# First full version of the fused three-step residual convolution and linear-attention kernel: software-pipelined image pairs, hand-placed semaphores, split-precision matmuls

A Trainium2 kernel in raw Bass, reviewed for correctness before it was run.

## The reference

~~~python
import numpy as np
import jax
import jax.numpy as jnp
def _softmax(x, axis=-1):
    return jax.nn.softmax(x, axis=axis)
def _gelu(x):
    return jax.nn.gelu(x, approximate=True)
def _silu(x):
    return jax.nn.silu(x)
def _sigmoid(x):
    return jax.nn.sigmoid(x)
def _layernorm(x, axis=-1, eps=1e-05):
    m = jnp.mean(x, axis=axis, keepdims=True)
    v = jnp.var(x, axis=axis, keepdims=True)
    return (x - m) / jnp.sqrt(v + eps)
def _scatter_add(tgt, idx, src, axis=0):
    return tgt.at[idx].add(src)
def _segment_sum(src, seg, n):
    return jax.ops.segment_sum(src, seg, n)
kernel_name = 'mk_conv_seq_d2_conv_nchw128_r2_b4e403'
def setup_inputs(seed: int=0):
    np.random.seed(seed)
    _w = jnp.asarray
    def _rec_inputs():
        import jax
        import jax.numpy as jnp
        _gk = jax.random.key(seed)
        x = -0.000125 + 0.9999 * jax.random.normal(jax.random.fold_in(_gk, 1), (16, 64, 64, 64), jnp.float32)
        return x
    x = _rec_inputs()
    def _L0_conv_setup():
        import jax, jax.numpy as jnp
        import numpy as np
        from jax import lax
        H_STEP = 1.0 / 3.0
        N_STEPS = 3
        def _conv(x, w):
            return lax.conv_general_dilated(x, w, window_strides=(1, 1), padding='SAME', dimension_numbers=('NCHW', 'OIHW', 'NCHW'))
        key = jax.random.key(seed)
        ks = jax.random.split(key, 5)
        B, C, H, W = (16, 64, 64, 64)
        fan_in = C * 9
        return {'x': jax.random.normal(ks[0], (B, C, H, W), dtype=jnp.float32), 'w1': jax.random.normal(ks[1], (C, C, 3, 3), dtype=jnp.float32) * (2.0 / fan_in) ** 0.5, 'b1': jax.random.normal(ks[2], (C,), dtype=jnp.float32) * 0.01, 'w2': jax.random.normal(ks[3], (C, C, 3, 3), dtype=jnp.float32) * (2.0 / fan_in) ** 0.5, 'b2': jax.random.normal(ks[4], (C,), dtype=jnp.float32) * 0.01}
    _L0_conv_all = _L0_conv_setup()
    _L0_conv_in = {k: v for k, v in _L0_conv_all.items() if k in ('w1', 'b1', 'w2', 'b2')}
    del _L0_conv_all
    def _L1_conv_setup():
        import jax, jax.numpy as jnp
        import numpy as np
        MIDC = 64
        HEADS = 8
        HEADC = MIDC // HEADS
        EPS = 1e-05
        def _ln(t, w, b):
            m = t.mean(-1, keepdims=True)
            s = jnp.std(t, axis=-1, ddof=1, keepdims=True)
            return w * ((t - m) / (s + EPS)) + b
        key = jax.random.key(seed)
        ks = jax.random.split(key, 8)
        B, C, H, W = (8, MIDC, 128, 128)
        s = 1.0 / np.sqrt(C)
        x = jax.random.normal(ks[0], (B, C, H, W), dtype=jnp.float32)
        qkv_w = jax.random.normal(ks[1], (3 * C, C), dtype=jnp.float32) * s
        o1_w = jax.random.normal(ks[2], (C, C), dtype=jnp.float32) * s
        o2_w = jax.random.normal(ks[3], (C, C), dtype=jnp.float32) * s
        kln_w = 1.0 + 0.1 * jax.random.normal(ks[4], (HEADS, 1, HEADC), dtype=jnp.float32)
        kln_b = 0.1 * jax.random.normal(ks[5], (HEADS, 1, HEADC), dtype=jnp.float32)
        vln_w = 1.0 + 0.1 * jax.random.normal(ks[6], (HEADS, 1, HEADC), dtype=jnp.float32)
        vln_b = 0.1 * jax.random.normal(ks[7], (HEADS, 1, HEADC), dtype=jnp.float32)
        return {'x': x, 'qkv_w': qkv_w, 'o1_w': o1_w, 'o2_w': o2_w, 'kln_w': kln_w, 'kln_b': kln_b, 'vln_w': vln_w, 'vln_b': vln_b}
    _L1_conv_all = _L1_conv_setup()
    _L1_conv_in = {k: v for k, v in _L1_conv_all.items() if k in ('qkv_w', 'o1_w', 'o2_w', 'kln_w', 'kln_b', 'vln_w', 'vln_b')}
    del _L1_conv_all
    return {'x': x, 'L0_conv_w1': _L0_conv_in['w1'], 'L0_conv_b1': _L0_conv_in['b1'], 'L0_conv_w2': _L0_conv_in['w2'], 'L0_conv_b2': _L0_conv_in['b2'], 'L1_conv_qkv_w': _L1_conv_in['qkv_w'], 'L1_conv_o1_w': _L1_conv_in['o1_w'], 'L1_conv_o2_w': _L1_conv_in['o2_w'], 'L1_conv_kln_w': _L1_conv_in['kln_w'], 'L1_conv_kln_b': _L1_conv_in['kln_b'], 'L1_conv_vln_w': _L1_conv_in['vln_w'], 'L1_conv_vln_b': _L1_conv_in['vln_b']}
def reference(x, L0_conv_w1, L0_conv_b1, L0_conv_w2, L0_conv_b2, L1_conv_qkv_w, L1_conv_o1_w, L1_conv_o2_w, L1_conv_kln_w, L1_conv_kln_b, L1_conv_vln_w, L1_conv_vln_b):
    import jax
    import jax.numpy as jnp
    def _L0_conv_ref(x, w1, b1, w2, b2):
        import jax, jax.numpy as jnp
        import numpy as np
        from jax import lax
        H_STEP = 1.0 / 3.0
        N_STEPS = 3
        def _conv(x, w):
            return lax.conv_general_dilated(x, w, window_strides=(1, 1), padding='SAME', dimension_numbers=('NCHW', 'OIHW', 'NCHW'))
        for _ in range(N_STEPS):
            t = jax.nn.relu(_conv(x, w1) + b1[None, :, None, None])
            x = x + H_STEP * (_conv(t, w2) + b2[None, :, None, None])
        return jax.nn.relu(x)
    def _L1_conv_ref(x, qkv_w, o1_w, o2_w, kln_w, kln_b, vln_w, vln_b):
        import jax, jax.numpy as jnp
        import numpy as np
        MIDC = 64
        HEADS = 8
        HEADC = MIDC // HEADS
        EPS = 1e-05
        def _ln(t, w, b):
            m = t.mean(-1, keepdims=True)
            s = jnp.std(t, axis=-1, ddof=1, keepdims=True)
            return w * ((t - m) / (s + EPS)) + b
        B, C, H, W = x.shape
        hc = C // HEADS
        N = H * W
        qkv = jnp.einsum('oc,bchw->bhwo', qkv_w, x)
        qkv = qkv.reshape(B, N, HEADS, 3 * hc).transpose(0, 2, 1, 3)
        q, k, v = jnp.split(qkv, 3, axis=-1)
        k = _ln(k, kln_w, kln_b)
        v = _ln(v, vln_w, vln_b)
        kv = jnp.einsum('bhnd,bhne->bhde', k, v) / N
        o = jnp.einsum('bhnd,bhde->bhne', q, kv)
        o = o.transpose(0, 2, 1, 3).reshape(B, H, W, C).transpose(0, 3, 1, 2)
        ret = o + x
        u = jnp.einsum('oc,bchw->bohw', o1_w, ret)
        u = jax.nn.gelu(u, approximate=False)
        u = jnp.einsum('oc,bchw->bohw', o2_w, u) + x
        return jax.nn.gelu(u, approximate=False)
    def _gn(v, G=32, eps=1e-05):
        B_, C_, H_, W_ = v.shape
        g = v.reshape(B_, G, C_ // G, H_, W_)
        m = jnp.mean(g, axis=(2, 3, 4), keepdims=True)
        s = jnp.var(g, axis=(2, 3, 4), keepdims=True)
        return ((g - m) / jnp.sqrt(s + eps)).reshape(v.shape)
    def _ln_c(v, eps=1e-06):
        m = jnp.mean(v, axis=1, keepdims=True)
        s = jnp.var(v, axis=1, keepdims=True)
        return (v - m) / jnp.sqrt(s + eps)
    def _ln_t(v, eps=1e-05):
        m = jnp.mean(v, axis=-1, keepdims=True)
        s = jnp.var(v, axis=-1, keepdims=True)
        return (v - m) / jnp.sqrt(s + eps)
    def _to_tokens(v):
        B_, C_, H_, W_ = v.shape
        return v.reshape(B_, C_, H_ * W_).transpose(0, 2, 1)
    def _from_tokens(t, like):
        B_, C_, H_, W_ = like.shape
        return t.transpose(0, 2, 1).reshape(B_, C_, H_, W_)
    x = _L0_conv_ref(x, L0_conv_w1, L0_conv_b1, L0_conv_w2, L0_conv_b2)
    x = _L1_conv_ref(x, L1_conv_qkv_w, L1_conv_o1_w, L1_conv_o2_w, L1_conv_kln_w, L1_conv_kln_b, L1_conv_vln_w, L1_conv_vln_b)
    return x
_drawn_inputs = setup_inputs
def setup_inputs(seed=0):
    import zlib
    import numpy as np
    out = dict(_drawn_inputs(seed))
    spreads = {}
    factors = {'L0_conv_b1': 8.0, 'L0_conv_b2': 8.0}
    for name, (base, spread) in spreads.items():
        noise = np.random.default_rng([zlib.crc32(name.encode()), seed]).standard_normal(out[name].shape)
        drawn = base * np.exp(spread * noise) if base else spread * noise
        out[name] = jnp.asarray(drawn.astype(out[name].dtype))
    for name, factor in factors.items():
        out[name] = (out[name] * factor).astype(out[name].dtype)
    return out
~~~

## The kernel

A first version; none has passed the check yet.

The kernel keeps two images in SBUF at a time, two image rows per 128-partition group. It runs the three residual steps as 3x3 convolutions over a skewed row layout, so each output chunk needs six shifted products. Every operand of the convolutions, the k/v projection and the `up` and `down` products is split into a float32r high and low part, and three matmuls recover near-fp32 accuracy. While pair i is convolved, the attention block of pair i-1 is spread over the gaps between chunks by `SCHEDULE`. Its normalised k/v outer product, affine terms, query weights and `o1_w` are folded into one 64x64 matrix per image.

~~~python
import concourse.bass as bass
from concourse import mybir
from contextlib import ExitStack
F32 = mybir.dt.float32
F32R = mybir.dt.float32r
ALU = mybir.AluOpType
ACT = mybir.ActivationFunctionType
AX = mybir.AxisListType
IMAGES, CH, ROWS, COLS = 16, 64, 64, 64
P = 2 * CH
PAIRS = IMAGES // 2
GROUPS = ROWS // 2
SKEWED = GROUPS + 1
PIX = GROUPS * COLS
STEPS = 3
H_STEP = 1.0 / 3.0
K = 3
PADDED = COLS + 2
BANK = 512
HEADS, HD = 8, 8
KV = 2 * CH
LN_EPS = 1e-5
ONE = CH + 1
BLOCKS = PIX // P
PER_BANK = BANK // (2 * KV)
PROJ = BLOCKS // PER_BANK
PX_BANK = 2 * PER_BANK
TAILS = PIX // BANK
SIZES = ((7, 7, 7, 6, 6), (8, 8, 8, 8))
SLOTS = [(k, k % 2, (k // 2) % 2, k // 4) for k in range(4 * STEPS)]
CHUNKS = [(slot, img, conv, step, sum(SIZES[conv][:n]), size)
          for slot, img, conv, step in SLOTS for n, size in enumerate(SIZES[conv])]
NC = len(CHUNKS)
SLOT_END = [sum(c[0] <= slot for c in CHUNKS) for slot in range(len(SLOTS))]
CONV_BANKS = 3
RING = 4
assert NC % CONV_BANKS == 0
X_SPLIT = {46: (0, 0), 47: (0, 1), 48: (1, 0), 49: (1, 1)}
SCHEDULE = [[] for _ in range(NC)]
for _img, _at in ((0, 0), (1, 14)):
    for _b in range(PROJ):
        SCHEDULE[_at + _b].append(("project", _img, _b))
    SCHEDULE[_at + 8].append(("deviation", _img, 0))
    for _b in range(PROJ):
        SCHEDULE[_at + 9 + _b // 2].append(("normalise", _img, _b))
    for _b in range(PROJ):
        SCHEDULE[_at + 10 + _b // 2].append(("outer", _img, _b))
    for _k in range(4):
        SCHEDULE[_at + 14 + _k].append(("fold", _img, _k))
for _img, _at in ((0, 27), (1, 33)):
    for _c in range(TAILS):
        SCHEDULE[_at + _c].append(("up", _img, _c))
    for _c in range(TAILS):
        SCHEDULE[_at + 1 + _c].append(("down", _img, _c))
RING_USES = [s for gap in SCHEDULE for s in gap if s[0] in ("project", "up", "down")]
assert len(RING_USES) % RING == 0
def conv_attention_kernel(nc, x, w1, b1, w2, b2, qkv_w, o1_w, o2_w, kln_w, kln_b, vln_w, vln_b, out):
    x_v = x.rearrange("(i k) c (j p) w -> i k p c j w", k=2, p=2)
    out_v = out.rearrange("(i k) c (j p) w -> i k p c j w", k=2, p=2)
    ctx = ExitStack()
    with ctx:
        def sb(name, shape, dt=F32):
            return ctx.enter_context(nc.sbuf_tensor(name, shape, dt))
        def sem(name):
            return ctx.enter_context(nc.semaphore(name))
        def pair_of(name, shape, dt=F32):
            return [sb(f"{name}{k}", shape, dt) for k in range(2)]
        x_in = pair_of("x_in", [P, GROUPS, COLS])
        x_res = pair_of("x_res", [P, GROUPS, COLS])
        x_hi = pair_of("x_hi", [P, GROUPS + 2, PADDED], F32R)
        x_lo = pair_of("x_lo", [P, GROUPS + 2, PADDED], F32R)
        t_hi = pair_of("t_hi", [P, SKEWED, PADDED], F32R)
        t_lo = pair_of("t_lo", [P, SKEWED, PADDED], F32R)
        drain = [sb(f"drain{k}", [P, BANK]) for k in range(CONV_BANKS)]
        f = pair_of("f", [P, PIX])
        f_hi = pair_of("f_hi", [P, PIX], F32R)
        f_lo = pair_of("f_lo", [P, PIX], F32R)
        kv = sb("kv", [P, BLOCKS * 2 * 2, ONE])
        squares = pair_of("squares", [P, BANK])
        variance = sb("variance", [P, PROJ, BANK // HD])
        rstd = sb("rstd", [P, PROJ, BANK // HD])
        g = pair_of("g", [P, BANK])
        g_hi = pair_of("g_hi", [P, BANK], F32R)
        g_lo = pair_of("g_lo", [P, BANK], F32R)
        y = [sb(f"y{k}", [P, BANK]) for k in range(4)]
        w_hi = sb("w_hi", [P, 2 * 2 * K, P], F32R)
        w_lo = sb("w_lo", [P, 2 * 2 * K, P], F32R)
        kvw_hi = sb("kvw_hi", [P, 2 * KV], F32R)
        kvw_lo = sb("kvw_lo", [P, 2 * KV], F32R)
        gw_hi = sb("gw_hi", [P, P], F32R)
        gw_lo = sb("gw_lo", [P, P], F32R)
        o2_hi = sb("o2_hi", [P, P], F32R)
        o2_lo = sb("o2_lo", [P, P], F32R)
        b1_col = sb("b1_col", [P, 1])
        b2_col = sb("b2_col", [P, 1])
        b2_third = sb("b2_third", [P, 1])
        ident = sb("ident", [P, P])
        ident2 = sb("ident2", [CH, 2, CH])
        head_mask = sb("head_mask", [CH, HEADS, HD])
        k_affine = sb("k_affine", [ONE, CH])
        v_affine = sb("v_affine", [ONE, CH])
        ln_cols = sb("ln_cols", [CH, 2])
        q_w = sb("q_w", [CH, CH])
        o1_t = sb("o1_t", [CH, CH])
        outer_sb = sb("outer_sb", [ONE, ONE])
        half_affine = sb("half_affine", [ONE, CH])
        kv_head = sb("kv_head", [CH, CH])
        mix = sb("mix", [CH, 2, CH])
        w_raw = [f[k][0:CH, 0:CH * K * K] for k in range(2)]
        w_taps = [f[k][0:CH, 1024:1024 + K * (K + 2) * CH].rearrange("o (x s c) -> o x s c", x=K, s=K + 2)
                  for k in range(2)]
        kv_rows = squares[0][:, 0:CH]
        kv_rows2 = squares[0][:, 0:2 * CH].rearrange("o (r c) -> o r c", r=2)
        o_rows = squares[1][0:CH, 0:2 * CH].rearrange("o (r c) -> o r c", r=2)
        o1_rows = squares[1][0:CH, 2 * CH:3 * CH]
        kvw_sum = g[0][:, 0:KV // HD]
        kvw_mean = g[0][:, 64:64 + KV // HD]
        kvw_centred = g[1][:, 0:KV]
        banks = [ctx.enter_context(nc.psum_tensor(f"bank{k}", [P, BANK], F32)) for k in range(8)]
        conv_ps = banks[0:CONV_BANKS]
        ring_ps = banks[CONV_BANKS:CONV_BANKS + RING]
        small_ps = banks[7]
        outer_ps = small_ps[0:ONE, 0:ONE]
        half_ps = small_ps[0:ONE, 128:128 + CH]
        head_ps = small_ps[0:CH, 192:192 + CH]
        mix_ps = small_ps[0:CH, 256:256 + CH]
        gw_ps = small_ps[:, 320:320 + CH]
        weights_in = sem("weights_in")
        zeroed = sem("zeroed")
        consts_made = sem("consts_made")
        taps_ready = sem("taps_ready")
        transposed = sem("transposed")
        setup_step = sem("setup_step")
        setup_done = sem("setup_done")
        conv_ready = sem("conv_ready")
        drained = sem("drained")
        edge_cleared = sem("edge_cleared")
        residual_added = sem("residual_added")
        final_relu = sem("final_relu")
        hi_written = sem("hi_written")
        conv_out = sem("conv_out")
        x_loaded = [sem(f"x_loaded{k}") for k in range(2)]
        x_hi_split = sem("x_hi_split")
        x_split = sem("x_split")
        proj_ready = sem("proj_ready")
        proj_taken = sem("proj_taken")
        squares_summed = sem("squares_summed")
        std_ready = sem("std_ready")
        std_eps = sem("std_eps")
        rstd_ready = sem("rstd_ready")
        normalised = sem("normalised")
        small_ready = sem("small_ready")
        gw_hi_written = sem("gw_hi_written")
        small_taken = sem("small_taken")
        up_ready = sem("up_ready")
        gelu_done = sem("gelu_done")
        g_hi_written = sem("g_hi_written")
        g_split = sem("g_split")
        down_ready = sem("down_ready")
        down_added = sem("down_added")
        y_ready = sem("y_ready")
        stored = [sem(f"stored{k}") for k in range(4)]
        block = ctx.enter_context(nc.Block())
        WEIGHT_DMAS = 2 + 4 + 3 * HEADS + 3 + 4
        @block.sync
        def _(sp):
            for k in range(2):
                for p in range(2):
                    sp.dma_start(x_in[k][CH * p:CH * p + CH, :, :], x_v[0, k, p]).then_inc(x_loaded[k], 16)
            for k in range(4):
                sp.sem_inc(stored[k], 32)
            def load(i, k):
                sp.wait_ge(conv_out, i * NC + SLOT_END[2 + k])
                for p in range(2):
                    sp.dma_start(x_in[k][CH * p:CH * p + CH, :, :], x_v[i + 1, k, p]).then_inc(x_loaded[k], 16)
            def store(a, k, c):
                sp.wait_ge(y_ready, a * 2 * TAILS + k * TAILS + c + 1)
                for p in range(2):
                    sp.dma_start(out_v[a, k, p][:, c * 8:c * 8 + 8, :],
                                 y[c][CH * p:CH * p + CH, :].rearrange("c (j w) -> c j w", w=COLS)
                                 ).then_inc(stored[c], 16)
            def iteration(i, loads, stores):
                if loads:
                    load(i, 0)
                    load(i, 1)
                if stores:
                    for k in range(2):
                        for c in range(TAILS):
                            store(i - 1, k, c)
            iteration(0, True, False)
            with sp.Fori(1, PAIRS - 1) as i:
                iteration(i, True, True)
            iteration(PAIRS - 1, False, True)
            iteration(PAIRS, False, True)
            for k in range(4):
                sp.wait_ge(stored[k], 32 * (1 + IMAGES))
        @block.gpsimd
        def _(pool):
            nc.gpsimd.memset(ident[:, :], 0.0).then_inc(zeroed, 1)
            nc.gpsimd.memset(head_mask[:, :, :], 1.0 / (ROWS * COLS)).then_inc(zeroed, 1)
            pool.wait_ge(zeroed, 2)
            nc.gpsimd.affine_select(out=ident[:, :], in_=ident[:, :], compare_op=ALU.not_equal, fill=1.0,
                                    base=0, pattern=[[-1, P]], channel_multiplier=1).then_inc(consts_made, 1)
            nc.gpsimd.affine_select(out=head_mask[:, :, :], in_=head_mask[:, :, :], compare_op=ALU.is_ge, fill=0.0,
                                    base=0, pattern=[[-HD, HEADS], [0, HD]], channel_multiplier=1).then_inc(zeroed, 1)
            pool.wait_ge(zeroed, 3)
            nc.gpsimd.affine_select(out=head_mask[:, :, :], in_=head_mask[:, :, :], compare_op=ALU.is_ge, fill=0.0,
                                    base=HD - 1, pattern=[[HD, HEADS], [0, HD]], channel_multiplier=-1
                                    ).then_inc(consts_made, 1)
            for k in range(2):
                for t in (t_hi, t_lo):
                    nc.gpsimd.memset(t[k][:, :, :].bitcast(F32), 0.0).then_inc(consts_made, 1)
            nc.gpsimd.memset(kv[:, :, CH:ONE], 1.0).then_inc(consts_made, 1)
        @block.scalar
        def _(act):
            for k, w in enumerate((w1, w2)):
                act.dma_start(w_raw[k], w.rearrange("o c y x -> o (c y x)")).then_inc(weights_in, 16)
            for p in range(2):
                act.dma_start(b1_col[CH * p:CH * p + CH, :], b1.rearrange("(c a) -> c a", a=1)).then_inc(weights_in, 16)
                act.dma_start(b2_col[CH * p:CH * p + CH, :], b2.rearrange("(c a) -> c a", a=1)).then_inc(weights_in, 16)
            qkv_v = qkv_w.rearrange("(h t d) c -> h t d c", h=HEADS, t=3)
            for h in range(HEADS):
                for t, (rows, at) in enumerate(((q_w, 0), (kv_rows, 0), (kv_rows, CH))):
                    act.dma_start(rows[at + HD * h:at + HD * (h + 1), :], qkv_v[h, t]).then_inc(weights_in, 16)
            act.dma_start(o1_rows, o1_w).then_inc(weights_in, 16)
            for r in range(2):
                act.dma_start(o_rows[:, r, :], o2_w).then_inc(weights_in, 16)
            for k, (w, b, mat) in enumerate(((kln_w, kln_b, k_affine), (vln_w, vln_b, v_affine))):
                act.dma_start(ln_cols[:, k:k + 1], w.rearrange("h a d -> (h d) a")).then_inc(weights_in, 16)
                act.dma_start(mat[CH:ONE, :], b.rearrange("h a d -> a (h d)")).then_inc(weights_in, 16)
            act.wait_ge(setup_done, 1)
            def drain_conv(i, n):
                slot, img, conv, step, g0, size = CHUNKS[n]
                act.wait_ge(conv_ready, i * NC + n + 1)
                if not (isinstance(i, int) and i == 0 and n < CONV_BANKS):
                    act.wait_ge(conv_out, i * NC + n - CONV_BANKS + 1)
                to, at = drain[n % CONV_BANKS][:, 0:size * COLS], conv_ps[n % CONV_BANKS][:, 0:size * COLS]
                if conv == 0:
                    nc.scalar.activation(to, at, ACT.Relu, bias=b1_col[:, :]).then_inc(drained, 1)
                else:
                    nc.scalar.activation(to, at, ACT.Identity, bias=b2_third[:, :], scale=H_STEP).then_inc(drained, 1)
            ring = {s: r % RING for r, s in enumerate(RING_USES)}
            def attention(a, n):
                for s in SCHEDULE[n]:
                    kind, img, k = s
                    if kind == "project":
                        done = a * 2 * PROJ + img * PROJ + k
                        act.wait_ge(proj_ready, done + 1)
                        if img and k == 0:
                            act.wait_ge(small_ready, a * 10 + 1)
                        ps = ring_ps[ring[s]]
                        nc.scalar.activation(kv[:, 2 * PX_BANK * k:2 * PX_BANK * (k + 1), 0:CH],
                                             ps[:, :].rearrange("p (g c) -> p g c", c=CH), ACT.Copy)
                        if img or k >= 2:
                            act.wait_ge(squares_summed, done - 1)
                        nc.scalar.activation(squares[k % 2][:, :], ps[:, :], ACT.Square).then_inc(proj_taken, 1)
                    elif kind == "deviation":
                        act.wait_ge(squares_summed, a * 2 * PROJ + (img + 1) * PROJ)
                        nc.scalar.activation(rstd[:, :, :], variance[:, :, :], ACT.Sqrt,
                                             scale=1.0 / (HD - 1)).then_inc(std_ready, 1)
                    elif kind == "up":
                        done = a * 2 * TAILS + img * TAILS + k
                        act.wait_ge(up_ready, done + 1)
                        if img or k >= 2:
                            act.wait_ge(g_split, done - 1)
                        nc.scalar.activation(g[k % 2][:, :], ring_ps[ring[s]][:, :], ACT.Gelu).then_inc(gelu_done, 1)
                    elif kind == "down":
                        act.wait_ge(down_added, a * 2 * TAILS + img * TAILS + k + 1)
                        nc.scalar.activation(y[k][:, :], y[k][:, :], ACT.Gelu).then_inc(y_ready, 1)
            def iteration(i, convs, attends):
                for n in range(NC):
                    if convs:
                        drain_conv(i, n)
                    if attends:
                        attention(i - 1, n)
            iteration(0, True, False)
            with act.Fori(1, PAIRS - 1) as i:
                iteration(i, True, True)
            iteration(PAIRS - 1, True, True)
            iteration(PAIRS, False, True)
        @block.vector
        def _(dve):
            v = nc.vector
            steps = 0
            def link(instruction):
                nonlocal steps
                steps += 1
                instruction.then_inc(setup_step, 1)
                dve.wait_ge(setup_step, steps)
            for k in range(2):
                v.memset(x_hi[k][:, :, :].bitcast(F32), 0.0)
                v.memset(x_lo[k][:, :, :].bitcast(F32), 0.0)
            v.memset(kvw_hi[:, :].bitcast(F32), 0.0)
            v.memset(kvw_lo[:, :].bitcast(F32), 0.0)
            v.memset(gw_hi[:, :].bitcast(F32), 0.0)
            v.memset(gw_lo[:, :].bitcast(F32), 0.0)
            v.memset(o2_hi[:, :].bitcast(F32), 0.0)
            for k in range(2):
                v.memset(w_taps[k][:, :, 0, :], 0.0)
                v.memset(w_taps[k][:, :, K + 1, :], 0.0)
            link(v.memset(o2_lo[:, :].bitcast(F32), 0.0))
            dve.wait_ge(weights_in, 16 * WEIGHT_DMAS)
            for k in range(2):
                raw = w_raw[k].rearrange("o (c y x) -> o y x c", y=K, x=K)
                for r in range(K):
                    v.tensor_copy(w_taps[k][:, :, 1 + r, :], raw[:, r if k == 0 else K - 1 - r, :, :])
            link(v.tensor_copy(kv_rows2[:, 1, :], kv_rows2[:, 0, :]))
            v.tensor_scalar(b2_third[:, :], b2_col[:, :], H_STEP, None, ALU.mult)
            dve.wait_ge(consts_made, 2)
            v.tensor_copy(ident2[:, 0, :], ident[0:CH, 0:CH])
            v.tensor_copy(ident2[:, 1, :], ident[0:CH, 0:CH])
            v.tensor_scalar(k_affine[0:CH, :], ident[0:CH, 0:CH], ln_cols[:, 0:1], None, ALU.mult)
            v.tensor_scalar(v_affine[0:CH, :], ident[0:CH, 0:CH], ln_cols[:, 1:2], None, ALU.mult
                            ).then_inc(taps_ready, 1)
            def split_setup(hi, lo, value):
                link(v.tensor_copy(hi, value))
                v.tensor_tensor(lo, value, hi.bitcast(F32), ALU.subtract)
            dve.wait_ge(transposed, 1)
            for k in range(2):
                for xx in range(K):
                    for half in range(2):
                        at = (k * 2 + (half if k == 0 else 1 - half)) * K + xx
                        split_setup(w_hi[:, at, :], w_lo[:, at, :], banks[k * K + xx][:, half * P:half * P + P])
            heads = banks[6][:, 0:KV].rearrange("p (h d) -> p h d", d=HD)
            link(v.tensor_reduce(kvw_sum, heads, AX.X, ALU.add))
            link(v.tensor_scalar(kvw_mean, kvw_sum, 1.0 / HD, None, ALU.mult))
            link(v.tensor_tensor(kvw_centred.rearrange("p (h d) -> p h d", d=HD), heads,
                                 kvw_mean.rearrange("p (h a) -> p h a", a=1).broadcast_to([P, KV // HD, HD]),
                                 ALU.subtract))
            for p in range(2):
                rows = slice(CH * p, CH * p + CH)
                split_setup(kvw_hi[rows, KV * p:KV * p + KV], kvw_lo[rows, KV * p:KV * p + KV], kvw_centred[rows, :])
                split_setup(o2_hi[rows, CH * p:CH * p + CH], o2_lo[rows, CH * p:CH * p + CH], banks[7][rows, 0:CH])
            link(v.tensor_copy(o1_t[:, :], banks[7][0:CH, CH:2 * CH]))
            def split_x(i, k, half):
                groups = slice(16 * half, 16 * half + 16)
                inner = slice(16 * half + 1, 16 * half + 17)
                dve.wait_ge(x_loaded[k], 32 * (i + 1))
                v.tensor_copy(x_hi[k][:, inner, 1:COLS + 1], x_in[k][:, groups, :]).then_inc(x_hi_split, 1)
                dve.wait_ge(x_hi_split, i * 4 + 2 * k + half + 1)
                v.tensor_tensor(x_lo[k][:, inner, 1:COLS + 1], x_in[k][:, groups, :],
                                x_hi[k][:, inner, 1:COLS + 1].bitcast(F32), ALU.subtract).then_inc(x_split, 1)
            for k in range(2):
                for half in range(2):
                    split_x(0, k, half)
            dve.wait_ge(consts_made, 7)
            v.memset(kvw_sum, 0.0).then_inc(setup_done, 1)
            def take_conv(i, n):
                slot, img, conv, step, g0, size = CHUNKS[n]
                dve.wait_ge(drained, i * NC + n + 1)
                value = drain[n % CONV_BANKS][:, 0:size * COLS].rearrange("p (j w) -> p j w", w=COLS)
                if conv == 0:
                    hi, lo = (t[img][:, g0:g0 + size, 1:COLS + 1] for t in (t_hi, t_lo))
                    before = 2 * sum(c[2] == 0 for c in SLOTS[:slot])
                    c1_slots = 2 * sum(c[2] == 0 for c in SLOTS)
                    if g0 == 0:
                        v.memset(value[CH:P, 0, :], 0.0).then_inc(edge_cleared, 1)
                        dve.wait_ge(edge_cleared, i * c1_slots + before + 1)
                    if g0 + size == SKEWED:
                        v.memset(value[0:CH, size - 1, :], 0.0).then_inc(edge_cleared, 1)
                        dve.wait_ge(edge_cleared, i * c1_slots + before + 2)
                else:
                    before = sum(c[2] for c in CHUNKS[:n])
                    groups = slice(g0, g0 + size)
                    pixels = slice(g0 * COLS, (g0 + size) * COLS)
                    source = (x_in if step == 0 else x_res)[img][:, groups, :]
                    total = x_res[img][:, groups, :] if step < STEPS - 1 else value
                    v.tensor_tensor(total, value, source, ALU.add).then_inc(residual_added, 1)
                    dve.wait_ge(residual_added, i * sum(c[2] for c in CHUNKS) + before + 1)
                    value = total
                    if step == STEPS - 1:
                        value = f[img][:, pixels]
                        v.tensor_scalar(value, drain[n % CONV_BANKS][:, :], 0.0, None, ALU.max).then_inc(final_relu, 1)
                        dve.wait_ge(final_relu, i * 2 * TAILS + img * TAILS + g0 // size + 1)
                        hi, lo = f_hi[img][:, pixels], f_lo[img][:, pixels]
                    else:
                        hi, lo = (t[img][:, g0 + 1:g0 + 1 + size, 1:COLS + 1] for t in (x_hi, x_lo))
                v.tensor_copy(hi, value).then_inc(hi_written, 1)
                dve.wait_ge(hi_written, i * NC + n + 1)
                v.tensor_tensor(lo, value, hi.bitcast(F32), ALU.subtract).then_inc(conv_out, 1)
            ring = {s: r % RING for r, s in enumerate(RING_USES)}
            def attention(a, n):
                for s in SCHEDULE[n]:
                    kind, img, k = s
                    bank = a * 2 * PROJ + img * PROJ + k
                    tail = a * 2 * TAILS + img * TAILS + k
                    if kind == "project":
                        dve.wait_ge(proj_taken, bank + 1)
                        v.tensor_reduce(variance[:, k, :], squares[k % 2][:, :].rearrange("p (h d) -> p h d", d=HD),
                                        AX.X, ALU.add).then_inc(squares_summed, 1)
                    elif kind == "deviation":
                        dve.wait_ge(std_ready, a * 2 + img + 1)
                        v.tensor_scalar(rstd[:, :, :], rstd[:, :, :], LN_EPS, None, ALU.add).then_inc(std_eps, 1)
                        dve.wait_ge(std_eps, a * 2 + img + 1)
                        v.reciprocal(rstd[:, :, :], rstd[:, :, :]).then_inc(rstd_ready, 1)
                        dve.wait_ge(rstd_ready, a * 2 + img + 1)
                    elif kind == "normalise":
                        rows = kv[:, 2 * PX_BANK * k:2 * PX_BANK * (k + 1), 0:CH].rearrange("p g (h d) -> p g h d", d=HD)
                        scale = rstd[:, k, :].rearrange("p (g h a) -> p g h a", h=HEADS, a=1)
                        v.tensor_tensor(rows, rows, scale.broadcast_to([P, 2 * PX_BANK, HEADS, HD]), ALU.mult
                                        ).then_inc(normalised, 1)
                    elif kind == "outer" and k == PROJ - 1:
                        dve.wait_ge(small_ready, a * 10 + img * 5 + 1)
                        v.tensor_copy(outer_sb[:, :], outer_ps).then_inc(small_taken, 1)
                    elif kind == "fold":
                        dve.wait_ge(small_ready, a * 10 + img * 5 + k + 2)
                        if k == 0:
                            v.tensor_copy(half_affine[:, :], half_ps).then_inc(small_taken, 1)
                        elif k == 1:
                            v.tensor_tensor(kv_head[:, :], head_ps, head_mask[:, :, :].rearrange("p h d -> p (h d)"),
                                            ALU.mult).then_inc(small_taken, 1)
                        elif k == 2:
                            v.tensor_tensor(mix[:, 0, :], mix_ps, ident2[:, 0, :], ALU.add)
                            v.tensor_tensor(mix[:, 1, :], mix_ps, ident2[:, 1, :], ALU.add).then_inc(small_taken, 1)
                        else:
                            for p in range(2):
                                rows, cols = slice(CH * p, CH * p + CH), slice(CH * p, CH * p + CH)
                                v.tensor_copy(gw_hi[rows, cols], gw_ps[rows, :]).then_inc(gw_hi_written, 1)
                                dve.wait_ge(gw_hi_written, a * 4 + img * 2 + p + 1)
                                low = v.tensor_tensor(gw_lo[rows, cols], gw_ps[rows, :],
                                                      gw_hi[rows, cols].bitcast(F32), ALU.subtract)
                            low.then_inc(small_taken, 1)
                    elif kind == "up":
                        dve.wait_ge(gelu_done, tail + 1)
                        if img or k >= 2:
                            dve.wait_ge(down_ready, tail - 1)
                        v.tensor_copy(g_hi[k % 2][:, :], g[k % 2][:, :]).then_inc(g_hi_written, 1)
                        dve.wait_ge(g_hi_written, tail + 1)
                        v.tensor_tensor(g_lo[k % 2][:, :], g[k % 2][:, :], g_hi[k % 2][:, :].bitcast(F32),
                                        ALU.subtract).then_inc(g_split, 1)
                    elif kind == "down":
                        dve.wait_ge(down_ready, tail + 1)
                        dve.wait_ge(stored[k], 32 * (a * 2 + img + 1))
                        v.tensor_tensor(y[k][:, :], ring_ps[ring[s]][:, :], f[img][:, BANK * k:BANK * (k + 1)],
                                        ALU.add).then_inc(down_added, 1)
            def iteration(i, convs, attends, splits):
                for n in range(NC):
                    if convs:
                        take_conv(i, n)
                    if attends:
                        attention(i - 1, n)
                    if splits and n in X_SPLIT:
                        split_x(i + 1, *X_SPLIT[n])
            iteration(0, True, False, True)
            with dve.Fori(1, PAIRS - 1) as i:
                iteration(i, True, True, True)
            iteration(PAIRS - 1, True, True, False)
            iteration(PAIRS, False, True, False)
        @block.tensor
        def _(pe):
            mm = nc.tensor.matmul
            pe.wait_ge(taps_ready, 1)
            for k in range(2):
                for xx in range(K):
                    for q in range(4):
                        nc.tensor.transpose(banks[k * K + xx][:, q * CH:q * CH + CH],
                                            w_taps[k][:, xx, q:q + 2, :].rearrange("o s c -> o (s c)"),
                                            ident[0:CH, 0:CH])
            nc.tensor.transpose(banks[6][:, 0:KV], kv_rows2.rearrange("o r c -> o (r c)"), ident[:, :])
            nc.tensor.transpose(banks[7][:, 0:CH], o_rows.rearrange("o r c -> o (r c)"), ident[0:CH, 0:CH])
            nc.tensor.transpose(banks[7][0:CH, CH:2 * CH], o1_rows, ident[0:CH, 0:CH]).then_inc(transposed, 1)
            pe.wait_ge(setup_done, 1)
            def three(ps, lhs, rhs, first, last):
                mm(ps, lhs[0], rhs[0], start=first, stop=False)
                mm(ps, lhs[1], rhs[0], start=False, stop=False)
                return mm(ps, lhs[0], rhs[1], start=False, stop=last)
            def convolve(i, n):
                slot, img, conv, step, g0, size = CHUNKS[n]
                if g0 == 0:
                    if slot < 2:
                        pe.wait_ge(x_split, i * 4 + 2 * slot + 2)
                    else:
                        pe.wait_ge(conv_out, i * NC + SLOT_END[slot - 2])
                if not (isinstance(i, int) and i == 0 and n < CONV_BANKS):
                    pe.wait_ge(drained, i * NC + n - CONV_BANKS + 1)
                hi, lo = (x_hi, x_lo) if conv == 0 else (t_hi, t_lo)
                ps = conv_ps[n % CONV_BANKS][:, 0:size * COLS]
                for stack in range(2):
                    for xx in range(K):
                        at = (conv * 2 + stack) * K + xx
                        groups, cols = slice(g0 + stack, g0 + stack + size), slice(xx, xx + COLS)
                        last = three(ps, (w_hi[:, at, :], w_lo[:, at, :]),
                                     (hi[img][:, groups, cols], lo[img][:, groups, cols]),
                                     stack == 0 and xx == 0, stack == 1 and xx == K - 1)
                last.then_inc(conv_ready, 1)
            ring = {s: r for r, s in enumerate(RING_USES)}
            def ring_free(a, s):
                r = ring[s]
                if r >= RING:
                    kind, img, k = RING_USES[r - RING]
                    if kind == "project":
                        pe.wait_ge(proj_taken, a * 2 * PROJ + img * PROJ + k + 1)
                    elif kind == "up":
                        pe.wait_ge(gelu_done, a * 2 * TAILS + img * TAILS + k + 1)
                    else:
                        pe.wait_ge(down_added, a * 2 * TAILS + img * TAILS + k + 1)
                return ring_ps[r % RING]
            def attention(a, n):
                for s in SCHEDULE[n]:
                    kind, img, k = s
                    tail = a * 2 * TAILS + img * TAILS + k
                    if kind == "project":
                        if k == 0:
                            pe.wait_ge(conv_out, (a + 1) * NC - (0 if img else TAILS))
                        ps = ring_free(a, s)
                        for j in range(PER_BANK):
                            at = slice(P * (PER_BANK * k + j), P * (PER_BANK * k + j + 1))
                            to = ps[:, 2 * KV * j:2 * KV * (j + 1)]
                            mm(to, f_hi[img][:, at], kvw_hi[:, :], start=True, stop=False)
                            mm(to, f_hi[img][:, at], kvw_lo[:, :], start=False, stop=False)
                            last = mm(to, f_lo[img][:, at], kvw_hi[:, :], start=False, stop=True)
                        last.then_inc(proj_ready, 1)
                    elif kind == "outer":
                        pe.wait_ge(normalised, a * 2 * PROJ + img * PROJ + k + 1)
                        if img and k == 0:
                            pe.wait_ge(small_taken, a * 10 + 5)
                        for j in range(PX_BANK):
                            at = 2 * (PX_BANK * k + j)
                            last = mm(outer_ps, kv[:, at, :], kv[:, at + 1, :], start=(k == 0 and j == 0),
                                      stop=(k == PROJ - 1 and j == PX_BANK - 1))
                        if k == PROJ - 1:
                            last.then_inc(small_ready, 1)
                    elif kind == "fold":
                        pe.wait_ge(small_taken, a * 10 + img * 5 + k + 1)
                        if k == 0:
                            last = mm(half_ps, outer_sb[:, :], k_affine[:, :], start=True, stop=True)
                        elif k == 1:
                            last = mm(head_ps, half_affine[:, :], v_affine[:, :], start=True, stop=True)
                        elif k == 2:
                            last = mm(mix_ps, kv_head[:, :], q_w[:, :], start=True, stop=True)
                        else:
                            last = mm(gw_ps, mix[:, :, :].rearrange("p r c -> p (r c)"), o1_t[:, :],
                                      start=True, stop=True)
                        last.then_inc(small_ready, 1)
                    elif kind == "up":
                        if k == 0:
                            pe.wait_ge(small_taken, a * 10 + img * 5 + 5)
                        at = slice(BANK * k, BANK * (k + 1))
                        three(ring_free(a, s)[:, :], (gw_hi[:, :], gw_lo[:, :]), (f_hi[img][:, at], f_lo[img][:, at]),
                              True, True).then_inc(up_ready, 1)
                    elif kind == "down":
                        pe.wait_ge(g_split, tail + 1)
                        three(ring_free(a, s)[:, :], (o2_hi[:, :], o2_lo[:, :]), (g_hi[k % 2][:, :], g_lo[k % 2][:, :]),
                              True, True).then_inc(down_ready, 1)
            def iteration(i, convs, attends):
                for n in range(NC):
                    if convs:
                        convolve(i, n)
                    if attends:
                        attention(i - 1, n)
            iteration(0, True, False)
            with pe.Fori(1, PAIRS - 1) as i:
                iteration(i, True, True)
            iteration(PAIRS - 1, True, True)
            iteration(PAIRS, False, True)
_INS = ["x", "L0_conv_w1", "L0_conv_b1", "L0_conv_w2", "L0_conv_b2", "L1_conv_qkv_w", "L1_conv_o1_w", "L1_conv_o2_w",
        "L1_conv_kln_w", "L1_conv_kln_b", "L1_conv_vln_w", "L1_conv_vln_b"]
def kernel(**inputs):
    import numpy as np
    import concourse.bacc as bacc
    from concourse.bass_utils import run_bass_kernel_spmd
    nc = bacc.Bacc("TRN2", target_bir_lowering=False, num_devices=1, dynamic_dma_scratch_size=1024)
    arrays, args = {}, []
    for name in _INS:
        a = np.ascontiguousarray(inputs[name])
        arrays[f"in_{name}"] = a
        args.append(nc.dram_tensor(f"in_{name}", a.shape, mybir.dt.from_np(a.dtype), kind="ExternalInput").ap())
    args.append(nc.dram_tensor("out", (IMAGES, CH, ROWS, COLS), F32, kind="ExternalOutput").ap())
    conv_attention_kernel(nc, *args)
    r = run_bass_kernel_spmd(nc, [arrays], core_ids=[0])
    return r.results[0]["out"]
~~~

## The check

The check is the build for the chip, then a run in the instruction-level simulator with its race detector on. The run must end, and the outputs must be finite and agree with the reference within bounds. The ways it can end:

A. it passes
B. a data race: two accesses to the same memory (SBUF, PSUM or DRAM) that nothing orders, a PSUM bank conflict among them
C. a semaphore race: a wait that different increments can meet, or an increment or clear that is not ordered with a wait and can change what the wait sees
D. deadlock or hang: instructions wait on each other for ever, whether the build finds the cycle, the simulator stops, or the run times out
E. NaN or inf turns up in an output or on the way
F. wrong values: finite, but they differ from the reference by more than the check allows
G. a read of memory that was never written or still holds another tile's data, or an access out of bounds
H. the build refuses the kernel: no space, an operand or instruction that the hardware rules do not allow, or a check of the builder such as low-precision accumulation
I. the chip stops the program with an error

## The review, before the run

**Space.** The SBUF tiles sum to about 224,120 bytes per partition. With `dynamic_dma_scratch_size=1024` about 228,350 remain, so padding fits. PSUM uses exactly eight one-bank tensors. About 39 semaphores are declared.

**Geometry.** conv0 output group g holds row 2g in the lower half and row 2g-1 in the upper. The tap windows `q:q+2` give the right ky for all four stack/half pairs. The reversed taps with `1 - half` do the same for conv1. Rows -1 and 64 are cleared by the two edge memsets. Reads end at x group 34 and t group 33, both in bounds.

**Convolution pipeline.** NC is 54, a multiple of 3.
- PE waits `drained` for chunk n-3 before reusing a bank.
- ACT waits `conv_out` for chunk n-3 before reusing `drain`.
- A slot start waits for `SLOT_END[slot - 2]`, the same image's previous slot.
- Writes to `x_hi` and `t_hi` follow `drained` of a later chunk, so PE has finished reading.
- `edge_cleared` makes 12 increments per pair, `residual_added` 24 and `final_relu` 8; all match their waits.

**Input reload.** `load` waits until slot 2+k has consumed `x_in[k]`. `split_x` waits for both DMAs, 32 per pair. The splits at chunks 46 to 49 follow PE's last reads of x in chunks 36 to 45.

**Ring banks.** There are 32 uses per pair, a multiple of 4. The first four uses have no wait in `ring_free`, which looks suspicious. However, `project` with k=0 waits `conv_out` at `(a + 1) * NC - TAILS`. DVE reaches that count only after gap 37, where it has taken the last `down` and has already seen the last `gelu_done`. The reuse is ordered.

**Bank 7.** PE and DVE alternate through `small_ready` and `small_taken`, ten each per pair. The outer group stays open over gaps 10 to 13 or 24 to 27, and no fold falls inside. Image 1 waits `a * 10 + 5`. The next pair's image 0 is covered by the `up` wait on `a*10 + 10`.

**kv, squares, rstd.** Image 1's overwrite of `kv` waits for `small_ready`. The next image 0 is ordered by `up_ready`, which follows the outer product in PE order. `squares` is reused two banks later under `done - 1`; across pairs the `deviation` wait covers it. The `kv` Copy has no increment, but the following Square carries it on the same in-order engine. The mix pair and the setup memsets rely on the same rule.

**Gate matrix and tails.** `gw_hi` for image 1 is rewritten at gap 31, after PE's `up(0,3)` at gap 30, through `small_ready`. `g` and `g_hi` alternate under `g_split` and `down_ready`. `stored` starts at 32, and DVE needs `32 * (a * 2 + img + 1)`. The final count is 544, as SP expects.

**Deadlock.** PE in gap n depends on DVE or ACT work from gap n-1 or earlier. ACT performs `up` before `down` inside a gap, so DVE receives `gelu_done` before ACT waits for `down_added`. No cycle appears.

**Same-engine hazards.** Every DVE read after its own write that was traced has a semaphore wait: the hi/lo pairs, the in-place `rstd` steps, the residual sums and the linked setup.

**Uninitialised reads.** Padding, the ones column of `kv` and the off-diagonal weight blocks are zeroed or filled before `setup_done`. Matmuls fill every PSUM region read. Starting the second `project` group clears written-bits, not data, as the Trainium skill's PSUM page states.

**Numerics.** Centring the k/v weights replaces mean subtraction; `1.0 / (HD - 1)` gives ddof=1, and eps is added after the square root. The head mask carries 1/4096. The affine matrices, residual identity and transposes match the reference. Three split products leave errors far below a normal bound.

**Least trust.** Builder acceptance: float32r tiles zeroed through `.bitcast(F32)` memsets, and register-valued waits inside `Fori`. Nothing shown forbids them, but nothing shown confirms them. Seeding a DMA semaphore with `sp.sem_inc(stored[k], 32)` is also unusual: the skill's DMA page wants such a semaphore at zero on first DMA use, though the counts here are unambiguous.

Chances: A 0.63, B 0.09, C 0.04, D 0.04, E 0.02, F 0.06, G 0.02, H 0.09, I 0.01.

Forecast: A.

## The result

The version passed the check.

## Why

The run ended with finite, matching values, so the build, the race detector and the comparison all accepted the version. No earlier try and no run with a part left out is shown. The reasons below come from reading and counting, and each slip named is not run.

**First four ring uses of a pair.** `ring_free` waits only when `r >= RING`. The cover is PE's wait `pe.wait_ge(conv_out, (a + 1) * NC - (0 if img else TAILS))`. For image 0 that count is `a * 54 + 50`, so chunk 49 of pair a is through DVE. DVE takes that chunk only after gap 37, which holds the previous pair's last `down`. The last four ring uses are three `down` banks, which DVE itself reads, and one `up` bank, whose `gelu_done` DVE has awaited. If the last tail stood in gap 49 or later, this wait would no longer cover it, and another wait would have to keep PE from overwriting a bank still being read. The assert `len(RING_USES) % RING == 0` (32 uses, 4 banks) keeps the round-robin order of the fixed bank map unbroken from pair to pair.

**Bank 7.** The outer product of each image accumulates 32 matmuls, over the 64 groups of 65 columns in `kv`, in gaps 10 to 13 and 24 to 27. The folds start at gaps 14 and 28. A fold issued inside either span would clear the written-bits of the open sum, in the quadrants it writes, through its `start=True`, and the next outer product would overwrite there instead of add. `small_ready` and `small_taken` each make ten increments per pair, matching the factors `a * 10` and `img * 5`.

**Convolution pipeline.** PE reuses a bank after `drained` reaches `i * NC + n - CONV_BANKS + 1`, and ACT reuses a `drain` tile after the same count of `conv_out`. Because 54 is a multiple of 3, the tile index `n % CONV_BANKS` also stays in step across pairs. One less in either count could admit the chunk before the bank's or tile's previous chunk had been read out.

**Single buffers shared by two images.** ACT overwrites `kv` for image 1 only after `act.wait_ge(small_ready, a * 10 + 1)`. DVE rewrites `gw_hi` for image 1 at gap 31, behind `small_ready`. PE issues that increment after its image 0 `up` matmuls, which end at gap 30. Moving that fold ahead of those matmuls could give image 0 the wrong matrix.

**Setup scratch.** The raw weights and taps live in `f`, other weight rows live in `squares`, and the sums, means and centred key/value weights in `g`. Columns 0 to 575 and 1024 to 1983 of `f` do not overlap. DVE waits `transposed` before it goes on, and ACT and PE wait `setup_done`, so no working write reaches the scratch early.

**Output tiles.** Each of the four `stored` semaphores starts at 32 and gains 64 per pair. The wait `32 * (a * 2 + img + 1)` therefore passes at once for the first image and afterwards needs the previous store of that tile. The final count is 32 + 8 * 64 = 544.

**Space.** The tiles take 224,120 bytes per partition. The Trainium skill's SBUF page gives 224 KiB active and a usual 16 KiB descriptor scratch, which would leave 212,992. `dynamic_dma_scratch_size=1024` is what makes room.

**Numbers.** Centring the key and value weights per head removes the mean. `scale=1.0 / (HD - 1)` gives the unbiased variance, and `LN_EPS` is added after the root, as in the reference.

The pass does not show how much margin the values had, or which of these orders is the tightest.

## On a chip

The skill's DMA page asks that a DMA semaphore be zero at its first DMA use, while the code seeds each one with `sp.sem_inc(stored[k], 32)`; the simulator accepted this, and a chip run is not shown. The skill's ScalarE page gives table error budgets, loose for square root, so what `ACT.Sqrt` and `ACT.Gelu` add to this kernel's error on silicon is also open.

## The review in hindsight

The forecast was right. The deciding step was following the missing wait in `ring_free` to the `conv_out` wait of the first `project`, and seeing that DVE reaches that count only after gap 37. That closed the most suspicious place with a number.

The place named as least trusted, builder acceptance of the `.bitcast(F32)` memsets and of the register-valued waits inside `Fori`, was accepted. The seeded `stored` semaphore also passed the simulator.

There is one real gap. The review never treats the setup scratch that aliases `f`, `squares` and `g`, although the views of `f` and `squares` are shared by DMA, DVE and PE, and all three buffers are later overwritten. The `transposed` and `setup_done` waits settle it. The line on numerics also calls the split-product error "far below a normal bound" without a figure.

## What to carry to other kernels

Where the first uses of a ring have no wait of their own, look for a wait on another semaphore whose count can only be reached after the last readers of the previous round, and work that count out. Where accumulation groups share a PSUM bank, list the steps between a group's first and last matmul and check that no other `start=True` into that bank falls among them, since the skill's PSUM page says it clears the bits of the whole bank in the quadrants written. When setup data is staged in working buffers, close each alias as well.
